# A change to a kernel

A Trainium2 kernel in Tile. Each change is traced through the code before it is run; then its result is given, and at the end why.

## The inputs

From the reference program:

~~~python
kernel_name = 'mk_conv_seq_d2_conv_nchw64_a5f704'
~~~

The reference program's inputs, by name, type and shape:

~~~text
x: float32 [8, 64, 64, 64]
L0_conv_wq: float32 [64, 64]
L0_conv_bq: float32 [64]
L0_conv_wk: float32 [64, 64]
L0_conv_bk: float32 [64]
L0_conv_wv: float32 [64, 64]
L0_conv_bv: float32 [64]
L1_conv_move1: float32 [1, 64, 1, 1]
L1_conv_w1: float32 [64, 64, 1, 1]
L1_conv_cb1: float32 [64]
L1_conv_gamma1: float32 [64]
L1_conv_beta1: float32 [64]
L1_conv_rm1: float32 [64]
L1_conv_rv1: float32 [64]
L1_conv_move3: float32 [1, 64, 1, 1]
L1_conv_w3: float32 [64, 64, 3, 3]
L1_conv_cb3: float32 [64]
L1_conv_gamma3: float32 [64]
L1_conv_beta3: float32 [64]
L1_conv_rm3: float32 [64]
L1_conv_rv3: float32 [64]
L1_conv_move5: float32 [1, 64, 1, 1]
L1_conv_w5: float32 [64, 64, 5, 5]
L1_conv_cb5: float32 [64]
L1_conv_gamma5: float32 [64]
L1_conv_beta5: float32 [64]
L1_conv_rm5: float32 [64]
L1_conv_rv5: float32 [64]
L1_conv_gw: float32 [64, 16]
L1_conv_gb: float32 [64]
~~~

## The kernel

This version passes the check below. Lines that stand in the diff are not repeated here, as marked.

~~~python
from contextlib import ExitStack
import concourse.bass as bass
import concourse.tile as tile
from concourse import mybir
from concourse._compat import with_exitstack
from concourse.masks import make_identity
F32 = mybir.dt.float32
BF16 = mybir.dt.bfloat16
I32 = mybir.dt.int32
AF = mybir.ActivationFunctionType
ALU = mybir.AluOpType
AX = mybir.AxisListType
PSUM = bass.MemoryType.PSUM
P = 128
C = 64
HH = 64
N = HH * HH
KS = (1, 3, 5)
QB = 512
NQ = N // QB
NK = N // P
# ... lines 22 to 30 stand in the diff
    of = out.rearrange("b c h w -> (b c) (h w)")
    img = [slice(0, C), slice(C, P)]
    cp = ctx.enter_context(tc.tile_pool(name="const", bufs=1))
# ... lines 34 to 40 stand in the diff
    ps_m = ctx.enter_context(tc.tile_pool(name="ps_m", bufs=2, space=PSUM))
    def m_tile(name):
        return ps_m.tile([P, QB], F32, tag="m", name=name)
    def load_x(name, rows):
        xt = xp.tile([P, N], F32, tag="x", name=f"x_{name}")
# ... lines 46 to 219 stand in the diff
            for h in range(2):
                for b in range(2):
                    nc.tensor.matmul(
                        ps[img[h], b, :],
                        self.x[img[b], bass.ds(j * P + h * H, H)],
                        self.q[qb][img[b], :],
                        start=True,
                        stop=neg is None,
                    )
            if neg is not None:
                for b in range(2):
                    nc.tensor.matmul(ps[:, b, :], ones[img[b], :], neg[img[b], :], start=False, stop=True)
            e = ep.tile([P, 2, QB], F32, tag="e", name=f"e_{self.name}_{qb}_{j}")
            nc.scalar.activation(e, ps, AF.Exp, scale=1.0 / 8.0)
            return e
        def weighted(self, qb, j, e):
            if j == 0:
                self.acc[qb] = ps_a.tile([P, 2, QB], F32, tag="acc", name=f"acc_{self.name}_{qb}")
            for b in range(2):
                for h in range(2):
                    nc.tensor.matmul(
                        self.acc[qb][img[b], h, :],
                        self.v[img[h], j, img[b]],
                        e[img[h], b, :],
                        start=(j == 0),
                        stop=(j == NK - 1),
                    )
        def summed(self, qb, j, e):
# ... lines 248 to 262 stand in the diff
            for b in range(2):
                nc.tensor.matmul(self.sums_p[img[b], :], ones[:, 0:C], es[:, b, :], start=True, stop=True)
        def reciprocals(self, qb, part):
            if part == 0:
# ... lines 267 to 319 stand in the diff
                nc.scalar.activation(self.s[qb], self.z[0], AF.Identity, bias=shift, scale=scale[:, 0:1])
                if qb == 0:
                    self.gap = self.tile(sm, "gap", 0, (P, NQ))
                return
            gap = dict(accum_out=self.gap[:, qb : qb + 1]) if n == 2 else {}
# ... lines 325 to 335 stand in the diff
            nc.vector.reciprocal(self.gt, self.gt)
        def store(self, qb, rows):
            s = self.s.pop(qb)
            nc.vector.scalar_tensor_tensor(s, s, self.gt, self.x2.pop(qb), ALU.mult, ALU.add)
            nc.sync.dma_start(out=of[rows, bass.ts(qb, QB)], in_=s)
    def rows_of(pr):
        return slice(pr * P, (pr + 1) * P)
# ... lines 343 to 417 stand in the diff
            at = plan(g)
            p = pairs[pr]
            for j in range(NK):
                new = (p, qb, j, p.scores(qb, j))
                if pending is not None:
                    pending[0].weighted(*pending[1:])
                    pending[0].summed(*pending[1:])
                for f, a in at.pop(j, ()):
                    f(*a)
                pending = new
# ... lines 428 to 450 stand in the diff
    nc.vector.tensor_scalar(nb_, nb_, 0.0, None, ALU.is_equal)
    pb = m_tile("pb")
    nc.tensor.matmul(pb[:, 0:1], ones, nb_, start=True, stop=True)
    good = sm.tile([P, 1], I32, tag="good", name="good")
    nc.vector.tensor_copy(good, pb[:, 0:1])
    n_good = nc.values_load(good[0:1, 0:1])
    with tc.If(n_good < P):
        neg = sm.tile([P, QB], F32, tag="neg", bufs=1, name="neg")
        nc.vector.memset(neg, 0.0)
        with tc.For_i(0, n_pairs * P, P) as row:
            rows = bass.ds(row, P)
# ... lines 462 to 482 stand in the diff
                for h in range(QB // P):
                    part = sm.tile([P, 2, NQ], F32, tag="part", name=f"part_{qb}_{h}")
                    for kb_ in range(NQ):
                        ps = ps_s.tile([P, 2, QB], F32, tag="s", name=f"px_{qb}_{h}_{kb_}")
                        for b in range(2):
                            nc.tensor.matmul(
                                ps[:, b, :],
                                p.q[qb][img[b], bass.ts(h, P)],
                                p.x[img[b], bass.ts(kb_, QB)],
                                start=True,
                                stop=True,
                            )
                        nc.vector.tensor_reduce(part[:, :, kb_], ps, AX.X, ALU.max)
                    nm = sm.tile([P, 2], F32, tag="nmx", name=f"nmx_{qb}_{h}")
                    nc.vector.tensor_reduce(nm, part, AX.X, ALU.max, negate=True)
                    pn = m_tile(f"pn_{qb}_{h}")
                    for b in range(2):
                        nc.tensor.matmul(
                            pn[C * b : C * b + 1, 0:P], nm[:, b : b + 1], ident, start=True, stop=True
                        )
                        nc.vector.tensor_copy(
                            neg[C * b : C * b + 1, bass.ts(h, P)], pn[C * b : C * b + 1, 0:P]
                        )
                for j in range(NK):
                    e = p.scores(qb, j, neg)
                    p.weighted(qb, j, e)
                    p.summed(qb, j, e)
                p.weighted_out(qb)
# ... lines 511 to 525 stand in the diff
def kernel(**inputs):
    import numpy as np
    import concourse.bacc as bacc
    from concourse.bass_utils import run_bass_kernel_spmd
    def twice(w):
        a, b = w.shape
        z = np.zeros((2 * a, 2 * b), w.dtype)
        z[:a, :b] = w
        z[a:, b:] = w
        return z
    def conv(name):
        return np.asarray(inputs["L1_conv_" + name])
    lin = {n: np.asarray(inputs["L0_conv_" + n]) for n in ("wq", "wk", "wv", "bq", "bv")}
    groups = 4
    cg = C // groups
    order = np.arange(C).reshape(cg, groups).T.reshape(C)
    gw, gb = conv("gw"), conv("gb")
    gate_w = np.zeros((C, C), gw.dtype)
    for new, old in enumerate(order):
        g = old // cg
        gate_w[g * cg : (g + 1) * cg, new] = gw[old]
# ... lines 547 to 552 stand in the diff
        "wk": twice(lin["wk"]),
        "wv": twice(lin["wv"].T),
        "vecs": np.concatenate([vecs, vecs], axis=0),
# ... lines 556 to 561 stand in the diff
    nc = bacc.Bacc("TRN2", target_bir_lowering=False, num_devices=1)
    args = [
        nc.dram_tensor(n, a.shape, mybir.dt.from_np(a.dtype), kind="ExternalInput").ap()
        for n, a in arrays.items()
    ]
    res = nc.dram_tensor("out", arrays["in_x"].shape, F32, kind="ExternalOutput").ap()
    with tile.TileContext(nc) as tc:
        conv_seq_kernel(tc, *args, res)
    r = run_bass_kernel_spmd(nc, [arrays], core_ids=[0])
    return r.results[0]["out"]
~~~

## The check

Each version is built for the chip and then run in the instruction-level simulator with its race detector on. The run must end, and the outputs must be finite and agree with the reference within bounds. A version can fail by a data race, a semaphore race, a deadlock, NaN or inf, wrong values, a read of memory that it has not written, or a refusal by the build. The simulator fills memory that was never written with NaN and refuses most reads of bytes that still belong to an earlier tile. Tile gives a tile its slot at its first write; tiles of one tag take their slots in the order in which the code first writes them, while other ready work may be reordered; a deadlock over slots is found when the kernel is built.

## Change 1, to the kernel above

~~~diff
--- before.py
+++ after.py
@@ -22,9 +22,11 @@
 ROWS = QB // HH
 H = C
 BN_EPS = 1e-5
+TAPS = [[(r, m) for r in range(k) for m in range((k + 1) // 2)] for k in KS]
+N_PAIRS = sum(len(t) for t in TAPS)
 LOW, HIGH = 1e-20, 1e20
 @with_exitstack
-def conv_seq_kernel(ctx, tc, x, wq, wk, wv, vecs, w1, w3, w5, gw, out):
+def conv_seq_kernel(ctx, tc, x, wq, wk, wv, vecs, w1, w3, w5, wt2, gw, out):
     nc = tc.nc
     n_pairs = x.shape[0] * x.shape[1] // P
     xf = x.rearrange("b c h w -> (b c) (h w)")
@@ -34,7 +36,7 @@
     xp = ctx.enter_context(tc.tile_pool(name="xp", bufs=2))
     bp = ctx.enter_context(tc.tile_pool(name="blocks", bufs=10))
     ep = ctx.enter_context(tc.tile_pool(name="ep", bufs=4))
-    fp = ctx.enter_context(tc.tile_pool(name="fp", bufs=2))
+    fp = ctx.enter_context(tc.tile_pool(name="fp", bufs=1))
     sm = ctx.enter_context(tc.tile_pool(name="small", bufs=2))
     ps_s = ctx.enter_context(tc.tile_pool(name="ps_s", bufs=2, space=PSUM))
     ps_a = ctx.enter_context(tc.tile_pool(name="ps_a", bufs=1, space=PSUM))
@@ -46,174 +48,239 @@
         for c in range(4):
             nc.sync.dma_start(out=xt[:, bass.ts(c, N // 4)], in_=xf[rows, bass.ts(c, N // 4)])
         return xt
-    xt = load_x("0", slice(0, P))
     wq_s = cp.tile([P, P], F32, tag="wq", name="wq_s")
     wk_s = cp.tile([P, P], F32, tag="wk", name="wk_s")
     wv_s = cp.tile([P, P], F32, tag="wv", name="wv_s")
     gw_s = cp.tile([P, P], F32, tag="gw", name="gw_s")
     vec = cp.tile([P, 21], F32, tag="vec", name="vec")
-    for t, src in ((wq_s, wq), (wk_s, wk), (wv_s, wv), (vec, vecs), (gw_s, gw)):
+    for t, src in ((wq_s, wq), (wk_s, wk), (vec, vecs), (wv_s, wv)):
         nc.scalar.dma_start(out=t, in_=src)
+    w_all = xp.tile([P, 35 * C], F32, tag="x", name="w_all")
+    w_two = xp.tile([P, N_PAIRS, 2, C], F32, tag="v", name="w_two")
+    xt = load_x("0", slice(0, P))
+    taps = [slice(0, C), slice(C, 10 * C), slice(10 * C, 35 * C)]
+    for n in (2, 1, 0):
+        for h in range(2):
+            nc.sync.dma_start(
+                out=w_all[img[h], taps[n]], in_=(w1, w3, w5)[n].rearrange("o i a b -> o (i a b)")
+            )
+    nc.sync.dma_start(out=w_two, in_=wt2)
+    nc.sync.dma_start(out=gw_s, in_=gw)
     move, cb, gamma = vec[:, 0:3], vec[:, 3:6], vec[:, 6:9]
     beta, rm, rv = vec[:, 9:12], vec[:, 12:15], vec[:, 15:18]
     bq_s, bv_s, gb_s = vec[:, 18:19], vec[:, 19:20], vec[:, 20:21]
+    ones = cp.tile([P, P], F32, tag="ones", name="ones")
+    nc.vector.memset(ones, 1.0)
     ident = cp.tile([P, P], F32, tag="ident", name="ident")
     make_identity(nc, ident)
-    ident_b = cp.tile([P, P], BF16, tag="identb", name="ident_b")
-    nc.vector.tensor_copy(ident_b, ident)
-    ones = cp.tile([P, P], F32, tag="ones", name="ones")
-    nc.vector.memset(ones, 1.0)
-    mm = cp.tile([P, P], F32, tag="mm", name="mm")
-    t = m_tile("mm_p")
-    nc.tensor.matmul(t[:, 0:P], wq_s, wk_s, start=True, stop=True)
-    nc.tensor.matmul(t[:, P : P + 1], wk_s, bq_s, start=True, stop=True)
-    nc.vector.tensor_copy(mm, t[:, 0:P])
-    kb = cp.tile([P, 1], F32, tag="kb", name="kb")
-    nc.vector.tensor_copy(kb, t[:, P : P + 1])
-    bv2 = cp.tile([P, 1], F32, tag="bv2", name="bv2")
-    nc.vector.tensor_scalar(bv2, bv_s, 2.0, None, ALU.mult)
-    ngb = cp.tile([P, 1], F32, tag="ngb", name="ngb")
-    nc.vector.tensor_scalar(ngb, gb_s, -1.0, None, ALU.mult)
     wu = cp.tile([P, P], F32, tag="wu", name="wu")
     nc.gpsimd.memset(wu, 0.0)
     bad = cp.tile([P, QB], F32, tag="bad", name="bad")
     nc.gpsimd.memset(bad, 0.0)
+    wt = [cp.tile([P, len(tp), 2, C], BF16, tag=f"wt{n}", name=f"wt{n}") for n, tp in enumerate(TAPS)]
+    for t in wt:
+        nc.gpsimd.memset(t, 0.0)
     pads = [k // 2 for k in KS]
     sy = [None] + [
         cp.tile([P, 2, HH + k - 1, HH + k - 1], BF16, tag=f"s{k}", name=f"s{k}") for k in KS[1:]
     ]
     for t in sy[1:]:
         nc.gpsimd.memset(t, 0.0)
-    wt = []
+    mm = cp.tile([P, P], F32, tag="mm", name="mm")
+    kb = cp.tile([P, 1], F32, tag="kb", name="kb")
+    bv2 = cp.tile([P, 1], F32, tag="bv2", name="bv2")
+    ngb = cp.tile([P, 1], F32, tag="ngb", name="ngb")
+    inv = cp.tile([P, 3], F32, tag="inv", name="inv")
+    def projections():
+        t = m_tile("mm_p")
+        nc.tensor.matmul(t[:, 0:P], wq_s, wk_s, start=True, stop=True)
+        nc.tensor.matmul(t[:, P : P + 1], wk_s, bq_s, start=True, stop=True)
+        nc.vector.tensor_copy(mm, t[:, 0:P])
+        nc.vector.tensor_copy(kb, t[:, P : P + 1])
+        nc.vector.tensor_scalar(bv2, bv_s, 2.0, None, ALU.mult)
+        nc.vector.tensor_scalar(ngb, gb_s, -1.0, None, ALU.mult)
+        nc.vector.tensor_scalar(inv, rv, BN_EPS, None, ALU.add)
+        nc.scalar.activation(inv, inv, AF.Sqrt)
     sf = cp.tile([P, 3], F32, tag="sf", name="sf")
-    taps = [slice(0, C), slice(C, 10 * C), slice(10 * C, 35 * C)]
-    w_all = xp.tile([P, 35 * C], F32, tag="v", name="w_all")
-    sg_all = xp.tile([C, 35 * C], BF16, tag="x", name="sg_all")
-    for n, (k, w) in enumerate(zip(KS, (w1, w3, w5))):
-        kk = k * k
-        ws, sg = w_all[:, taps[n]], sg_all[:, taps[n]].rearrange("p (k c) -> p k c", c=C)
-        for h in range(2):
-            nc.scalar.dma_start(out=ws[img[h]], in_=w.rearrange("o i a b -> o (i a b)"))
-        nm = sm.tile([P, 1], F32, tag="nm", name=f"nm{k}")
-        nc.vector.tensor_reduce(nm, ws, AX.X, ALU.add, negate=True)
-        nc.vector.tensor_scalar(nm, nm, 1.0 / (C * kk), None, ALU.mult)
-        nc.vector.tensor_reduce(sf[:, n : n + 1], ws, AX.X, ALU.add, apply_absolute_value=True)
-        nc.vector.tensor_scalar(sf[:, n : n + 1], sf[:, n : n + 1], 1.0 / (C * kk), None, ALU.mult)
-        nc.scalar.activation(
-            sg, ws[0:C].rearrange("p (c k) -> p k c", k=kk), AF.Sign, bias=nm[0:C]
+    nm = cp.tile([P, 3], F32, tag="nm", name="nm")
+    def weight_mean(n):
+        one = slice(n, n + 1)
+        nc.vector.tensor_reduce(nm[:, one], w_all[:, taps[n]], AX.X, ALU.add, negate=True)
+        nc.vector.tensor_scalar(nm[:, one], nm[:, one], 1.0 / (C * KS[n] ** 2), None, ALU.mult)
+    def weight_scale(n):
+        one = slice(n, n + 1)
+        nc.vector.tensor_reduce(
+            sf[:, one], w_all[:, taps[n]], AX.X, ALU.add, apply_absolute_value=True
         )
-        pairs = [(r, m) for r in range(k) for m in range((k + 1) // 2)]
-        wn = cp.tile([P, len(pairs), 2, C], BF16, tag=f"wt{k}", name=f"wt{k}")
-        nc.gpsimd.memset(wn, 0.0)
-        wt.append(wn)
-        for i0 in range(0, len(pairs), 4):
-            some = pairs[i0 : i0 + 4]
-            pt = m_tile(f"pt{k}_{i0}")
-            ptv = pt.rearrange("p (i b c) -> p i b c", b=2, c=C)
-            for i, (r, m) in enumerate(some):
-                for b in range(2):
-                    for s in range(2):
-                        if 2 * m + s < k:
-                            half = img[b if s == 0 else 1 - b]
-                            nc.tensor.matmul(
-                                ptv[half, i, b, :],
-                                sg[:, r * k + 2 * m + s, :],
-                                ident_b[0:C, 0:C],
-                                start=True,
-                                stop=True,
-                            )
-            for i, (r, m) in enumerate(some):
-                for b in range(2):
-                    halves = slice(0, P) if 2 * m + 1 < k else img[b]
-                    nc.vector.tensor_copy(wn[halves, i0 + i, b, :], ptv[halves, i, b, :])
-    inv = cp.tile([P, 3], F32, tag="inv", name="inv")
-    nc.vector.tensor_scalar(inv, rv, BN_EPS, None, ALU.add)
-    nc.scalar.activation(inv, inv, AF.Sqrt)
-    nc.vector.reciprocal(inv, inv)
-    nc.vector.tensor_tensor(inv, inv, gamma, ALU.mult)
+        nc.vector.tensor_scalar(sf[:, one], sf[:, one], 1.0 / (C * KS[n] ** 2), None, ALU.mult)
     scale = cp.tile([P, 3], F32, tag="scale", name="scale")
-    nc.vector.tensor_tensor(scale, inv, sf, ALU.mult)
     sh3 = cp.tile([P, 3], F32, tag="sh3", name="sh3")
-    nc.vector.tensor_tensor(sh3, cb, rm, ALU.subtract)
-    nc.vector.tensor_tensor(sh3, sh3, inv, ALU.mult)
-    nc.vector.tensor_tensor(sh3, sh3, beta, ALU.add)
     shift = cp.tile([P, 1], F32, tag="shift", name="shift")
-    nc.vector.tensor_reduce(shift, sh3, AX.X, ALU.add)
+    def norms():
+        nc.vector.reciprocal(inv, inv)
+        nc.vector.tensor_tensor(inv, inv, gamma, ALU.mult)
+        nc.vector.tensor_tensor(scale, inv, sf, ALU.mult)
+        nc.vector.tensor_tensor(sh3, cb, rm, ALU.subtract)
+        nc.vector.tensor_tensor(sh3, sh3, inv, ALU.mult)
+        nc.vector.tensor_tensor(sh3, sh3, beta, ALU.add)
+        nc.vector.tensor_reduce(shift, sh3, AX.X, ALU.add)
+    first_of = [0, len(TAPS[0]), len(TAPS[0]) + len(TAPS[1]), N_PAIRS]
+    diag = cp.tile([C, 3, C], F32, tag="diag", name="diag")
+    nmb = cp.tile([P, 3, C], F32, tag="nmb", name="nmb")
+    def mean_rows():
+        for n in range(3):
+            nc.vector.tensor_scalar(diag[:, n, :], ident[0:C, 0:C], nm[0:C, n : n + 1], None, ALU.mult)
+    def mean_rows_out():
+        pm = m_tile("nmb_p")
+        nc.tensor.matmul(
+            pm[:, 0 : 3 * C], ones[0:C, :], diag.rearrange("p n c -> p (n c)"), start=True, stop=True
+        )
+        nc.vector.tensor_copy(nmb, pm[:, 0 : 3 * C].rearrange("p (n c) -> p n c", c=C))
+    def centre(n):
+        ws = w_two[:, first_of[n] : first_of[n + 1]].rearrange("p t b c -> p (t b) c")
+        nc.vector.tensor_tensor(
+            ws, ws, nmb[:, n : n + 1, :].broadcast_to([P, 2 * len(TAPS[n]), C]), ALU.add
+        )
+    def weight_signs(n):
+        k, h = KS[n], KS[n] // 2
+        ws = w_two[:, first_of[n] : first_of[n + 1]].rearrange("p (r m) b c -> p r m b c", r=k)
+        wn = wt[n].rearrange("p (r m) b c -> p r m b c", r=k)
+        if h:
+            nc.scalar.activation(
+                wn[:, :, 0:h].rearrange("p r m b c -> p r (m b c)"),
+                ws[:, :, 0:h].rearrange("p r m b c -> p r (m b c)"),
+                AF.Sign,
+            )
+        for b in range(2):
+            nc.scalar.activation(wn[img[b], :, h, b, :], ws[img[b], :, h, b, :], AF.Sign)
     class Pair:
         def __init__(self, name, xt):
             self.name, self.x = name, xt
             self.v = xp.tile([P, NK, P], F32, tag="v", name=f"v_{name}")
             self.xs = sm.tile([P, 4], F32, tag="xs", name=f"xs_{name}")
             self.q, self.x2, self.s, self.y1, self.z, self.acc = {}, {}, {}, {}, {}, {}
-            self.es, self.r, self.eu = {}, {}, {}
+            self.es, self.r = {}, {}
         def tile(self, pool, tag, i, shape=(P, QB), dtype=F32):
             return pool.tile(list(shape), dtype, tag=tag, name=f"{tag}_{self.name}_{i}")
         def mean_part(self, c):
             nc.vector.tensor_reduce(self.xs[:, c : c + 1], self.x[:, bass.ts(c, N // 4)], AX.X, ALU.add)
-        def means(self):
-            xm = self.xm = self.tile(sm, "xm", 0, (P, 1))
-            nc.vector.tensor_reduce(xm, self.xs, AX.X, ALU.add)
-            nc.vector.tensor_scalar(xm, xm, 1.0 / N, None, ALU.mult)
-            pm = m_tile(f"pm_{self.name}")
-            nc.tensor.matmul(pm[:, 0:1], mm, xm, start=True, stop=True)
+        def mean_scores(self):
+            self.pm = m_tile(f"pm_{self.name}")
+            for c in range(4):
+                nc.tensor.matmul(
+                    self.pm[:, 0:1], mm, self.xs[:, c : c + 1], start=(c == 0), stop=(c == 3)
+                )
+        def mean_scores_out(self):
             self.mx = self.tile(sm, "mx", 0, (P, 1))
-            nc.vector.tensor_copy(self.mx, pm[:, 0:1])
-        def unary_weights(self):
+            nc.vector.tensor_scalar(self.mx, self.pm[:, 0:1], 1.0 / N, None, ALU.mult)
+        def value_weights(self):
+            wx = self.wx = self.tile(sm, "wx", 0, (P, C + 1))
+            for b in range(2):
+                nc.vector.tensor_copy(wx[img[b], 0:C], wv_s[img[b], img[b]])
+            nc.vector.tensor_tensor(wx[:, C : C + 1], self.mx, kb, ALU.add)
+        def values(self, g, unary=True):
+            pv = ps_s.tile([P, 2, QB], F32, tag="s", name=f"pv_{self.name}_{g}")
+            w = C + 1
+            for i in range(4):
+                for h in range(2):
+                    for b in range(2):
+                        nc.tensor.matmul(
+                            pv[img[h], b, i * w : (i + 1) * w],
+                            self.x[img[b], bass.ds((4 * g + i) * P + h * H, H)],
+                            self.wx[img[b], :],
+                            start=True,
+                            stop=True,
+                        )
+            pvv = pv[:, :, 0 : 4 * w].rearrange("p b (t c) -> p b t c", c=w)
+            nc.scalar.copy(
+                self.v[:, 4 * g : 4 * g + 4, :].rearrange("p t (b c) -> p b t c", b=2),
+                pvv[:, :, :, 0:C],
+            )
+            if unary:
+                if g == 0:
+                    self.eu = self.tile(sm, "eu", 0, (P, 2, NK))
+                nc.scalar.activation(
+                    self.eu[:, :, 4 * g : 4 * g + 4], pvv[:, :, :, C], AF.Exp
+                )
+        def unary_part(self, g):
+            t = self.tile(sm, "cl", g)
+            tv = t.rearrange("p (t b c) -> p b t c", b=2, c=C)
+            nc.vector.tensor_tensor(
+                tv,
+                self.v[:, 4 * g : 4 * g + 4, :].rearrange("p t (b c) -> p b t c", b=2),
+                self.eu[:, :, 4 * g : 4 * g + 4].unsqueeze(3).broadcast_to([P, 2, 4, C]),
+                ALU.mult,
+            )
+            if g == 0:
+                self.vu = t
+            else:
+                if g == 1:
+                    old, self.vu = self.vu, self.tile(fp, "vu", 0)
+                else:
+                    old = self.vu
+                nc.vector.tensor_tensor(self.vu, old, t, ALU.add)
+        def unary_sum(self):
+            su = self.tile(sm, "su2", 0, (P, 2))
+            nc.vector.tensor_reduce(su, self.eu, AX.X, ALU.add)
+            self.eub = self.tile(sm, "cl", "s")[:, 0:P]
+            for b in range(2):
+                nc.vector.tensor_scalar(self.eub[:, img[b]], ones[:, 0:C], su[:, b : b + 1], None, ALU.mult)
+        def unary_end(self):
+            po = self.po = m_tile(f"po_{self.name}")
+            for t in range(4):
+                nc.tensor.matmul(
+                    po[:, 0:1], self.vu[:, bass.ts(t, P)], ones[:, 0:1], start=(t == 0), stop=(t == 3)
+                )
+            nc.tensor.matmul(po[:, 1:2], self.eub, ones[:, 0:1], start=True, stop=True)
+        def unary_out(self):
+            su = self.tile(sm, "su", 0, (P, 1))
+            nc.vector.reciprocal(su, self.po[:, 1:2])
+            self.check(su, 1)
+            self.ou = self.tile(sm, "ou", 0, (P, 1))
+            nc.vector.scalar_tensor_tensor(self.ou, self.po[:, 0:1], su, bv2, ALU.mult, ALU.add)
+        def shifted_unary(self):
             u = self.tile(sm, "u", 0, (P, 1))
             nc.vector.tensor_tensor(u, self.mx, kb, ALU.add)
             for b in range(2):
                 nc.vector.tensor_scalar(wu[img[b], img[b]], ones[img[b], 0:C], u[img[b]], None, ALU.mult)
-            self.us = self.tile(sm, "us", 0, (P, NQ))
-            self.ux = self.tile(sm, "ux", 0, (P, NQ))
-        def unary_logits(self, nb):
-            pu = m_tile(f"pu_{self.name}_{nb}")
-            nc.tensor.matmul(pu, wu, self.x[:, bass.ts(nb, QB)], start=True, stop=True)
-            self.pu = pu
-            return pu
-        def unary_exp(self, nb, bias=0.0):
-            self.eu[nb] = self.tile(fp, "eu", nb)
-            nc.scalar.activation(
-                self.eu[nb], self.pu, AF.Exp, bias=bias, accum_out=self.us[:, nb : nb + 1]
-            )
-        def unary_sum(self, nb):
-            junk = self.tile(fp, "junk", nb)
-            nc.vector.scalar_tensor_tensor(
-                junk, self.eu.pop(nb), 1.0, self.x[:, bass.ts(nb, QB)], ALU.mult, ALU.mult,
-                accum_out=self.ux[:, nb : nb + 1],
-            )
-        def unary_end(self, checked):
-            su = self.tile(sm, "su", 0, (P, 1))
+            us = self.tile(sm, "us", 0, (P, NQ))
+            ux = self.tile(sm, "ux", 0, (P, NQ))
+            um = self.tile(sm, "um", 0, (P, NQ))
+            def logits(nb, again):
+                pu = m_tile(f"pu_{self.name}_{nb}_{again}")
+                nc.tensor.matmul(pu, wu, self.x[:, bass.ts(nb, QB)], start=True, stop=True)
+                return pu
+            for nb in range(NQ):
+                nc.vector.tensor_reduce(um[:, nb : nb + 1], logits(nb, 0), AX.X, ALU.max)
+            top = self.tile(sm, "top", 0, (P, 1))
+            nc.vector.tensor_reduce(top, um, AX.X, ALU.max, negate=True)
+            for nb in range(NQ):
+                one = slice(nb, nb + 1)
+                eu = self.tile(sm, "cl", f"e{nb}")
+                nc.scalar.activation(eu, logits(nb, 1), AF.Exp, bias=top, accum_out=us[:, one])
+                nc.vector.scalar_tensor_tensor(
+                    eu, eu, 1.0, self.x[:, bass.ts(nb, QB)], ALU.mult, ALU.mult, accum_out=ux[:, one]
+                )
+            su = self.tile(sm, "su", 1, (P, 1))
             xu = self.tile(sm, "xu", 0, (P, 1))
-            nc.vector.tensor_reduce(su, self.us, AX.X, ALU.add)
-            nc.vector.tensor_reduce(xu, self.ux, AX.X, ALU.add)
+            nc.vector.tensor_reduce(su, us, AX.X, ALU.add)
+            nc.vector.tensor_reduce(xu, ux, AX.X, ALU.add)
             nc.vector.reciprocal(su, su)
             nc.vector.tensor_tensor(xu, xu, su, ALU.mult)
-            if checked:
-                self.check(su, 1)
-            po = m_tile(f"po_{self.name}")
+            po = m_tile(f"pw_{self.name}")
             nc.tensor.matmul(po[:, 0:1], wv_s, xu, start=True, stop=True)
             self.ou = self.tile(sm, "ou", 0, (P, 1))
             nc.vector.tensor_tensor(self.ou, po[:, 0:1], bv2, ALU.add)
         def check(self, r, w):
-            cl = fp.tile([P, QB], F32, tag="cl", name="cl")
+            cl = fp.tile([P, QB], F32, tag="ck", bufs=1, name="ck")
             nc.gpsimd.tensor_scalar(cl[:, 0:w], r, HIGH, LOW, ALU.min, ALU.max)
             nc.gpsimd.tensor_tensor(cl[:, 0:w], r, cl[:, 0:w], ALU.subtract)
             nc.gpsimd.tensor_tensor(bad[:, 0:w], bad[:, 0:w], cl[:, 0:w], ALU.add)
-        def values(self, g):
-            self.pv = m_tile(f"pv_{self.name}_{g}")
-            for i in range(4):
-                nc.tensor.matmul(
-                    self.pv[:, bass.ts(i, P)], self.x[:, bass.ts(4 * g + i, P)], wv_s, start=True, stop=True
-                )
-        def values_out(self, g):
-            nc.scalar.copy(
-                self.v[:, 4 * g : 4 * g + 4, :], self.pv.rearrange("p (t c) -> p t c", c=P)
-            )
         def queries(self, qb):
             self.pq = m_tile(f"pq_{self.name}_{qb}")
             nc.tensor.matmul(self.pq, mm, self.x[:, bass.ts(qb, QB)], start=True, stop=True)
         def queries_out(self, qb):
-            self.q[qb] = self.tile(fp, "q", qb)
+            self.q[qb] = self.tile(sm, "q", qb)
             nc.vector.tensor_scalar(self.q[qb], self.pq, self.mx, None, ALU.subtract)
         def scores(self, qb, j, neg=None):
             ps = ps_s.tile([P, 2, QB], F32, tag="s", name=f"ps_{self.name}_{qb}_{j}")
@@ -248,15 +315,14 @@
             if j == 0:
                 self.first = e
             elif j == 1:
-                self.es[qb] = self.tile(fp, "es", qb, (P, 2, QB))
+                self.es[qb] = self.tile(sm, "es", qb, (P, 2, QB))
                 nc.vector.tensor_tensor(self.es[qb], self.first, e, ALU.add)
             else:
                 nc.vector.tensor_tensor(self.es[qb], self.es[qb], e, ALU.add)
         def weighted_out(self, qb):
             acc = self.acc[qb]
-            self.acc[qb] = self.tile(fp, "o", qb)
-            nc.scalar.copy(self.acc[qb], acc[:, 0, :])
-            nc.vector.tensor_tensor(self.acc[qb], acc[:, 1, :], self.acc[qb], ALU.add)
+            self.acc[qb] = self.tile(fp, "o", qb, (P, 2, QB))
+            nc.scalar.copy(self.acc[qb], acc)
         def sums(self, qb):
             self.sums_p = m_tile(f"su_{self.name}_{qb}")
             es = self.es.pop(qb)
@@ -267,53 +333,57 @@
                 self.r[qb] = self.tile(fp, "r", qb)
             c = bass.ts(part, P)
             nc.vector.reciprocal(self.r[qb][:, c], self.sums_p[:, c])
-        def finish(self, qb, checked):
-            if checked:
-                self.check(self.r[qb], QB)
-            x2 = self.x2[qb] = self.tile(bp, "x2", qb)
-            nc.vector.tensor_tensor(x2, self.acc.pop(qb), self.r.pop(qb), ALU.mult)
+        def added(self, qb):
+            self.x2[qb] = self.tile(bp, "x2", qb)
+            nc.vector.tensor_tensor(self.x2[qb], self.acc[qb][:, 0, :], self.acc[qb][:, 1, :], ALU.add)
+        def finish(self, qb, cols=slice(0, QB)):
+            x2 = self.x2[qb][:, cols]
+            nc.vector.tensor_tensor(x2, x2, self.r[qb][:, cols], ALU.mult)
             nc.vector.scalar_tensor_tensor(
-                x2, x2, self.ou, self.x[:, bass.ts(qb, QB)], ALU.add, ALU.add
+                x2, x2, self.ou, self.x[:, bass.ts(qb, QB)][:, cols], ALU.add, ALU.add
             )
+        def check_block(self, qb):
+            self.check(self.r[qb], QB)
         def signs(self, qb):
-            self.y1[qb] = sm.tile([P, QB], BF16, tag="y1", bufs=3, name=f"y1_{self.name}_{qb}")
+            self.y1[qb] = sm.tile([P, QB], BF16, tag="y1", bufs=4, name=f"y1_{self.name}_{qb}")
             nc.scalar.activation(self.y1[qb], self.x2[qb], AF.Sign, bias=move[:, 0:1])
-        def signs_wide(self, qb, n):
+        def signs_wide(self, qb, n, r0=0, r1=ROWS):
             pad, w = pads[n], HH + KS[n] - 1
-            rows = slice(qb * ROWS + pad, (qb + 1) * ROWS + pad)
+            rows = slice(qb * ROWS + r0 + pad, qb * ROWS + r1 + pad)
             flat = sy[n].rearrange("p b h w -> p b (h w)")
             a, z = rows.start * w, rows.stop * w
             for b in range(2):
                 nc.scalar.activation(
                     sy[n][img[b], b, rows, pad : pad + HH],
-                    self.x2[qb][img[b]].rearrange("p (h w) -> p h w", w=HH),
+                    self.x2[qb][img[b], r0 * HH : r1 * HH].rearrange("p (h w) -> p h w", w=HH),
                     AF.Sign,
                     bias=move[img[b], n : n + 1],
                 )
             for b in range(2):
                 nc.sync.dma_start(out=flat[img[1 - b], b, a - 1 : z - 1], in_=flat[img[b], b, a:z])
-        def conv(self, qb, n, part=0, parts=1):
-            k = KS[n]
-            if part == 0:
-                self.z[n] = m_tile(f"z{n}_{self.name}_{qb}")
-            if k == 1:
+        def conv(self, qb, n, z):
+            self.z[n] = z
+            for b in range(2):
+                if n == 0:
+                    nc.tensor.matmul(z[img[b], :], wt[0][:, 0, b, :], self.y1[qb], start=True, stop=True)
+            if n == 0:
+                return
+            for i, (r, m) in enumerate(TAPS[n]):
                 for b in range(2):
                     nc.tensor.matmul(
-                        self.z[n][img[b], :], wt[0][:, 0, b, :], self.y1[qb], start=True, stop=True
-                    )
-                return
-            taps = [(r, m) for r in range(k) for m in range((k + 1) // 2)]
-            each = len(taps) // parts
-            for i in range(part * each, (part + 1) * each):
-                r, m = taps[i]
-                for b in range(2):
-                    nc.tensor.matmul(
-                        self.z[n][img[b], :].rearrange("p (h w) -> p h w", w=HH),
+                        z[img[b], :].rearrange("p (h w) -> p h w", w=HH),
                         wt[n][:, i, b, :],
                         sy[n][:, b, bass.ds(qb * ROWS + r, ROWS), 2 * m : 2 * m + HH],
                         start=(i == 0),
-                        stop=(i == len(taps) - 1),
+                        stop=(i == len(TAPS[n]) - 1),
                     )
+        def convs(self, qb, pool, tag):
+            self.conv(qb, 0, m_tile(f"z0_{self.name}_{qb}"))
+            z = pool.tile([P, 2, QB], F32, tag=tag, name=f"z_{self.name}_{qb}")
+            self.conv(qb, 1, z[:, 0, :])
+            self.conv(qb, 2, z[:, 1, :])
+            for n in range(3):
+                self.conv_out(qb, n)
         def conv_out(self, qb, n):
             if n == 0:
                 self.s[qb] = self.tile(bp, "sb", qb)
@@ -325,11 +395,12 @@
             nc.vector.scalar_tensor_tensor(
                 self.s[qb], self.z[n], scale[:, n : n + 1], self.s[qb], ALU.mult, ALU.add, **gap
             )
+        def gate_mean(self):
+            self.ga = self.tile(sm, "ga", 0, (P, 1))
+            nc.vector.tensor_reduce(self.ga, self.gap, AX.X, ALU.add)
         def gate(self):
-            g = self.tile(sm, "g", 0, (P, 1))
-            nc.vector.tensor_reduce(g, self.gap, AX.X, ALU.add)
             pg = m_tile(f"pg_{self.name}")
-            nc.tensor.matmul(pg[:, 0:1], gw_s, g, start=True, stop=True)
+            nc.tensor.matmul(pg[:, 0:1], gw_s, self.ga, start=True, stop=True)
             self.gt = self.tile(sm, "gt", 0, (P, 1))
             nc.scalar.activation(self.gt, pg[:, 0:1], AF.Exp, bias=ngb, scale=-1.0 / N)
             nc.vector.tensor_scalar(self.gt, self.gt, 1.0, None, ALU.add)
@@ -343,75 +414,85 @@
     def attend(pairs):
         pending = None
         n_blocks = n_pairs * NQ
+        def block(g):
+            return pairs[g // NQ], g % NQ
         def plan(g):
             at = {}
             def put(i, f, *a):
                 at.setdefault(i, []).append((f, a))
             pr, qb = divmod(g, NQ)
-            me = pairs[pr] if pr < n_pairs else None
-            if 1 <= g <= n_blocks:
-                p, b = pairs[(g - 1) // NQ], (g - 1) % NQ
-                put(1, p.weighted_out, b)
-                put(2, p.sums, b)
+            def nx():
+                return pairs[pr + 1]
+            if g >= 1:
+                p, b = block(g - 1)
+                put(0, p.weighted_out, b)
+            if qb == 3 and pr >= 1:
+                put(0, pairs[pr - 1].gate)
+            if qb == 4 and pr + 1 < n_pairs:
+                put(0, lambda: nx().mean_scores())
+                put(0, lambda: nx().mean_scores_out())
+                put(1, lambda: nx().value_weights())
+            if qb == 0 and pr >= 1 or g == 1:
+                put(0, pairs[g // NQ].unary_end)
+                put(2, pairs[g // NQ].unary_out)
+            if g == 2:
+                put(0, mean_rows_out)
+            if g + 1 < n_blocks:
+                if qb < NQ - 1:
+                    put(0, pairs[pr].queries, qb + 1)
+                    put(0, pairs[pr].queries_out, qb + 1)
+                else:
+                    put(0, lambda: nx().queries(0))
+                    put(0, lambda: nx().queries_out(0))
+            if g >= 3:
+                put(0, block(g - 3)[0].convs, block(g - 3)[1], ps_a, "acc")
+            if g >= 1:
+                put(0, p.sums, b)
+                put(2, p.added, b)
                 for part in range(4):
                     put(3 + part, p.reciprocals, b, part)
-                put(7, p.finish, b, True)
+                put(7, p.finish, b)
+                put(8, p.check_block, b)
                 put(9, p.signs, b)
                 put(10, p.signs_wide, b, 1)
-                put(11, p.signs_wide, b, 2)
-            if g >= 2:
-                p, b = pairs[(g - 2) // NQ], (g - 2) % NQ
-                put(16, p.conv, b, 0)
-                put(18, p.conv_out, b, 0)
-                put(18, p.conv, b, 1)
-                put(21, p.conv_out, b, 1)
-                for part in range(3):
-                    put(20 + 2 * part, p.conv, b, 2, part, 3)
-                put(26, p.conv_out, b, 2)
-                if b == NQ - 1:
-                    put(28, p.gate)
-            if qb == 2 and 1 <= pr < n_pairs:
+                put(12, p.signs_wide, b, 2)
+            if qb == 2 and pr >= 1:
+                put(20, pairs[pr - 1].gate_mean)
+            if qb == 3 and pr >= 1:
                 for i in range(NQ):
-                    put(1 + 3 * i, pairs[pr - 1].store, i, rows_of(pr - 1))
-            if me is None:
-                return at
-            if g + 1 < n_blocks:
-                p, b = pairs[(g + 1) // NQ], (g + 1) % NQ
-                if p is not None:
-                    put(26, p.queries, b)
-                    put(29, p.queries_out, b)
-                else:
-                    put(26, lambda: pairs[pr + 1].queries(0))
-                    put(29, lambda: pairs[pr + 1].queries_out(0))
-            if pr == 0 and qb == 0:
-                put(0, me.unary_weights)
-                for nb in range(NQ):
-                    put(2 + 3 * nb, me.unary_logits, nb)
-                    put(2 + 3 * nb, me.unary_exp, nb)
-                    put(4 + 3 * nb, me.unary_sum, nb)
-                put(30, me.unary_end, True)
-            elif qb == 0:
-                put(14, me.unary_end, True)
+                    put(4 + 3 * i, pairs[pr - 1].store, i, rows_of(pr - 1))
+            if g == 0:
+                for i in range(NQ):
+                    put(max(4 * i - 1, 0), pairs[0].values, i)
+                    put(4 * i + 1, pairs[0].unary_part, i)
+                put(31, pairs[0].unary_sum)
+                for i, n in enumerate((2, 1, 0)):
+                    put(8 + 8 * i, weight_mean, n)
+                    put(12 + 8 * i, weight_scale, n)
+            if g == 1:
+                put(10, norms)
+                put(11, mean_rows)
+            if g == 2:
+                for n in range(3):
+                    put(12 + 5 * n, centre, n)
+                    put(14 + 5 * n, weight_signs, n)
             if pr + 1 < n_pairs:
-                def nx():
-                    return pairs[pr + 1]
                 if qb == 1:
                     def begin():
                         pairs[pr + 1] = Pair(str(pr + 1), load_x(str(pr + 1), rows_of(pr + 1)))
-                    put(0, begin)
+                    put(1, begin)
                 if qb == 3:
                     for c in range(4):
-                        put(13 + 4 * c, lambda c=c: nx().mean_part(c))
-                    put(28, lambda: nx().means())
-                    put(30, lambda: nx().unary_weights())
+                        put(14 + 4 * c, lambda c=c: nx().mean_part(c))
                 if qb >= 4:
                     for h in range(2):
-                        nb = 2 * (qb - 4) + h
-                        put(8 + 6 * h, lambda nb=nb: nx().unary_logits(nb))
-                        put(8 + 6 * h, lambda nb=nb: nx().unary_exp(nb))
-                        put(12 + 6 * h, lambda nb=nb: nx().unary_sum(nb))
-                        put(28 + 2 * h, lambda nb=nb: nx().values(nb))
-                        put(29 + 2 * h, lambda nb=nb: nx().values_out(nb))
+                        i = 2 * (qb - 4) + h
+                        put(14 + 8 * h, lambda i=i: nx().values(i))
+                        put(17 + 8 * h, lambda i=i: nx().unary_part(i))
+                    if qb == NQ - 1:
+                        put(28, lambda: nx().unary_sum())
+            if g == n_blocks - 1:
+                put(24, lambda: pairs[-1].convs(NQ - 3, ps_s, "s"))
             return at
         for g in range(n_blocks):
             pr, qb = divmod(g, NQ)
@@ -428,23 +509,35 @@
             assert not at, at.keys()
         pending[0].weighted(*pending[1:])
         pending[0].summed(*pending[1:])
-        for g in range(n_blocks, n_blocks + 2):
-            at = plan(g)
-            for i in sorted(at):
-                for f, a in at[i]:
-                    f(*a)
+        p, b = pairs[-1], NQ - 1
+        p.weighted_out(b)
+        p.sums(b)
+        p.added(b)
+        half = ROWS // 2
+        for h in range(2):
+            for part in (2 * h, 2 * h + 1):
+                p.reciprocals(b, part)
+            p.finish(b, bass.ts(h, QB // 2))
+            for n in (2, 1):
+                p.signs_wide(b, n, h * half, (h + 1) * half)
+        p.signs(b)
+        p.check_block(b)
+        p.convs(b - 1, ps_a, "acc")
+        p.convs(b, ps_s, "s")
+        p.gate_mean()
+        p.gate()
         for i in range(NQ):
-            pairs[-1].store(i, rows_of(n_pairs - 1))
+            p.store(i, rows_of(n_pairs - 1))
     with tc.manual_schedule():
+        projections()
         first = Pair("0", xt)
         for c in range(4):
             first.mean_part(c)
-        first.means()
+        first.mean_scores()
+        first.mean_scores_out()
         first.queries(0)
         first.queries_out(0)
-        for g in range(NQ):
-            first.values(g)
-            first.values_out(g)
+        first.value_weights()
         attend([first] + [None] * (n_pairs - 1))
     nb_ = sm.tile([P, 1], F32, tag="nb", name="nb")
     nc.vector.tensor_reduce(nb_, bad, AX.X, ALU.add, apply_absolute_value=True)
@@ -462,21 +555,12 @@
             p = Pair("g", load_x("g", rows))
             for c in range(4):
                 p.mean_part(c)
-            p.means()
-            p.unary_weights()
-            um = sm.tile([P, NQ], F32, tag="um", name="um")
-            for nb in range(NQ):
-                nc.vector.tensor_reduce(um[:, nb : nb + 1], p.unary_logits(nb), AX.X, ALU.max)
-            top = sm.tile([P, 1], F32, tag="top", name="top")
-            nc.vector.tensor_reduce(top, um, AX.X, ALU.max, negate=True)
-            for nb in range(NQ):
-                p.unary_logits(nb)
-                p.unary_exp(nb, bias=top)
-                p.unary_sum(nb)
-            p.unary_end(False)
+            p.mean_scores()
+            p.mean_scores_out()
+            p.value_weights()
+            p.shifted_unary()
             for g in range(NQ):
-                p.values(g)
-                p.values_out(g)
+                p.values(g, unary=False)
             for qb in range(NQ):
                 p.queries(qb)
                 p.queries_out(qb)
@@ -511,15 +595,15 @@
                 p.sums(qb)
                 for part in range(4):
                     p.reciprocals(qb, part)
-                p.finish(qb, False)
+                p.added(qb)
+                p.finish(qb)
             for qb in range(NQ):
                 for n in (1, 2):
                     p.signs_wide(qb, n)
             for qb in range(NQ):
                 p.signs(qb)
-                for n in range(3):
-                    p.conv(qb, n)
-                    p.conv_out(qb, n)
+                p.convs(qb, ps_a, "acc")
+            p.gate_mean()
             p.gate()
             for qb in range(NQ):
                 p.store(qb, rows)
@@ -547,6 +631,17 @@
     cols = [conv(f"{n}{k}").reshape(C) for n in ("move", "cb", "gamma", "beta", "rm", "rv") for k in KS]
     cols += [lin["bq"], lin["bv"], gb[order]]
     vecs = np.stack(cols, axis=1)
+    taps2 = np.zeros((2, C, N_PAIRS, 2, C), lin["wq"].dtype)
+    t = 0
+    for n, k in enumerate(KS):
+        w = conv(f"w{k}").transpose(2, 3, 1, 0)
+        for r, m in TAPS[n]:
+            for b in range(2):
+                for s in range(2):
+                    if 2 * m + s < k:
+                        taps2[s ^ b, :, t, b] = w[r, 2 * m + s]
+            t += 1
+    taps2 = taps2.reshape(P, N_PAIRS, 2, C)
     arrays = {
         "x": np.asarray(inputs["x"]),
         "wq": twice(lin["wq"]),
@@ -556,6 +651,7 @@
         "w1": conv("w1"),
         "w3": conv("w3"),
         "w5": conv("w5"),
+        "wt2": taps2,
         "gw": twice(gate_w),
     }
     arrays = {f"in_{n}": np.ascontiguousarray(a) for n, a in arrays.items()}
~~~

### Trace

1. The hunks, in the diff's order.
 - Constants `TAPS`, `N_PAIRS` and the input `wt2`; pool `fp` drops to `bufs=1`.
 - Setup: `w_all` (tag "x") and `w_two` (tag "v") borrow `xp` slots, signs are taken from `w_two` directly, and the preparation becomes functions.
 - `Pair`: `values` uses `ps_s` tag "s" and also produces unary logits; `q`, `es`, `cl` move to `sm`; `check` gets tag "ck".
 - `weighted_out` copies both banks of `acc` to "o"; `added` allocates `x2`; `convs` uses one "m" tile and one two-bank tile.
 - `plan`: convolutions lag three blocks, gate and stores move to `qb == 3`, and a new tail follows the loop.
 - Guarded branch: `shifted_unary`. Host: `taps2`.

2. Does `w_two` hold what `weight_signs` reads? N_PAIRS = 1 + 6 + 15 = 22, so a row is 22·2·64·4 = 11264 bytes, inside the 16384-byte "v" slot. `taps2[s ^ b, :, t, b]` puts tap s in half b or 1−b, as the removed `half = img[b if s == 0 else 1 - b]` did. For m < h both halves are signed. For m = h only `img[b]` is signed, and the other half keeps the memset zero. `centre` also moves the zero entries of `w_two`, but those are never signed. `nmb` is `ones` times a diagonal of `nm`, which gives the negative mean per output channel. The values agree.

3. Are the `xp` slots free in time? "x": `w_all` and `x_0` fill both. `x_1` comes at g = 1, j = 1, and the last `w_all` read is `weight_scale` at g = 0, j = 28. "v": `w_two` and `v_0`, then `v_1` at g = 4, j = 14, while the last read of `w_two` is at g = 2, j = 24. `x_2` at g = 9 follows `finish` of block 7 at g = 8, j = 7. All are released earlier in code order.

4. `values`: row half b writes bank b, column half h writes partitions `img[h]`, and the width is 4·65 = 260 columns. Each bank therefore sees one row tile, which matters because the Trainium skill's page on PSUM says different row tiles must not write one bank together. `weighted` reads `v[img[h], j, img[b]]`, the layout that `v` was given. In `unary_end` the second `start=True` clears bits in the bank only after column 0 has finished accumulating, so the sum stays.

5. "m", two slots, at g = 1, j = 0: `po_0` is held until j = 2, `pq` is read at once, and `su` is held until j = 6. `su` can use the slot of `pq` from the free pool. At g = 8 `z0` also passes through that one slot. In "acc", `weighted_out` reads the old tile, `convs` takes and empties the slot, and the next `acc` starts at j = 1. No cycle arises in either tag.

6. Shared `sy`: pair 1's block 0 is written at g = 9, j = 10, in rows 0 to 7 plus the pad. Pair 0's block 7 is convolved at g = 10 and reads from row 56. They are disjoint. In the tail, `signs_wide` of block 7 precedes `convs(b - 1)`, so the halo is present.

7. Is SBUF full? `fp` fell from 32 KiB (seven tags, two slots) to 10 KiB, and `sm` gained 16 KiB for `q`, `es` and `cl`. "y1", `diag`, `nmb`, `wx` and `eu` add about 3.5 KiB. The net is a decrease against the passing version.

8. `bp` has `bufs=10`, and `x2` is one of its tags. The first write is now `nc.vector.tensor_tensor(self.x2[qb], ...)` in `added`, placed by `put(2, p.added, b)`. The last read is in `store`, through `self.x2.pop(qb)`, placed by `put(4 + 3 * i, pairs[pr - 1].store, ...)` under `qb == 3`. Nothing else gives a slot back. The count, for two or more pairs:
 - g = 1 to 8, j = 2: pair 0's blocks 0 to 7 take 8 slots. None is stored.
 - g = 9, j = 2: pair 1's block 0, 9 slots.
 - g = 10, j = 2: pair 1's block 1, 10 slots, all in use.
 - g = 11, j = 2: pair 1's block 2 needs an eleventh slot. The first store of pair 0 stands at j = 4 of the same block.

9. Does the former plan meet the same bound? There `x2` was allocated in `finish` at j = 7, and stores ran at `qb == 2` from j = 1. At g = 10, j = 7 the tenth tile was taken after two stores had already been issued, so ten slots were enough. The new plan moved the stores a block later and the allocation from j = 7 to j = 2. Had the allocation stayed at j = 7, the stores at j = 4 and 7 would have come before it.

10. Can the store overtake `added`? Both are on `nc.vector`, and the Trainium skill describes that queue as strict FIFO. In the emitted order `added` of block 2 precedes `store(0)`, whose read of pair 0's `x2` would free the slot. The code is inside `with tc.manual_schedule():`, which by its name keeps the written order; its definition is not printed. If so, `added` waits for a release behind itself on its own engine. A scheduler free to advance other ready work could issue `store(0)` first, since its `gt` comes from `gate` at j = 0 and needs nothing of `added`. That is the remaining doubt.

11. Other tags, briefly. "sb" peaks at 9 at g = 11, j = 0. "o" is written at j = 0 and read at j = 2. "r" lives from j = 3 to j = 8 with one slot. "y1" holds at most 4. "cl" has two live at `unary_part(1)`, then fewer. "q" and "es" need two. Each is released earlier in code order.

12. Weighing: arithmetic, layouts, banks and the other tags hold. The one place that does not is tag "x2", where eleven tiles are live by code order against ten slots, with the freeing read later on the same engine. The forecast is a slot deadlock found at the build, certain if the manual schedule keeps code order and there are at least two pairs.

Verdict before the run: it deadlocks (chance of passing: 30 in 100).

### Result

The version deadlocked.

~~~text
DeadlockException: Deadlock detected!
Tile x2_1_2_5688 (needed by I-5689, InstTensorTensor from kernel.py::338) is waiting for a slot of tag 'x2' of pool 'blocks' (bufs=10); all of that tag's slots are held by x2_0_0_816, x2_0_1_1246, x2_0_2_1725, x2_0_3_2207, x2_0_4_2719, x2_0_5_3230, x2_0_6_3741, x2_0_7_4271, x2_1_0_4745, x2_1_1_5212.
Tile e_1_3_6_5737 (needed by I-5738, InstActivation from kernel.py::300) is waiting for a slot of tag 'e' of pool 'ep' (bufs=4); all of that tag's slots are held by e_1_3_2_5680, e_1_3_3_5695, e_1_3_4_5709, e_1_3_5_5724.
If the tiles on a line above must be live at the same time, raise bufs= for their tag or give some of them another tag.
  line 664, in kernel: with tile.TileContext(nc) as tc:
~~~

## Trying a fix

Step 8 found it: x2_1_2 is its eleventh tile, and the ten holders x2_0_0 to x2_1_1 are those it counts. The waiting e_1_3_6 likely follows from the stalled vector queue. Storing from j = 1, after `gate` at j = 0, frees a slot before `added`.

~~~diff
--- before.py
+++ after.py
@@ -461,5 +461,5 @@
             if qb == 3 and pr >= 1:
                 for i in range(NQ):
-                    put(4 + 3 * i, pairs[pr - 1].store, i, rows_of(pr - 1))
+                    put(1 + 3 * i, pairs[pr - 1].store, i, rows_of(pr - 1))
             if g == 0:
                 for i in range(NQ):
~~~

At g = 11 the store of pair 0's block 0 now precedes `added` at j = 2, so tag x2 peaks at ten. Later blocks allocate one tile each while several stores free theirs. No space is added. The vector queue meets the gate's result sooner, but its producers stand at j = 0 and do not need `added`. The chief doubt is a second fault that the build stopped short of, in the new tail or guarded branch. Chance of passing: 83 in 100.

The patched version passed the check.

The run confirms the slot order: with `put(1 + 3 * i, ...)` the version builds and passes; it was not run on a chip. This cures the fault and keeps ten slots. It gives up part of the distance between `gate` and the first store: one iteration remains of four. The forecast's "its producers stand at j = 0" is not exact: `gate` does, but `gate_mean` stands at j = 20 of the block before. Its "Later blocks allocate one tile each while several stores free theirs" is false: all eight stores stand at j = 1 to 22 of g = 11 itself, and the blocks after it allocate without a store until the next pair's stores, again with at most ten live.

## Why change 1 failed

A tile's first write waits for a free slot, and under a manual schedule the read that would free one may not stand behind that write on an in-order queue. The FIFO rule for VectorE is the Trainium skill's; the slot count is the code's. Before the change, `finish` allocated at j = 7 and `store` ran from j = 1 at `qb == 2`, so two stores preceded the tenth tile.

On a chip. The build stops while the instructions are being ordered, so no program exists and nothing reaches a chip.

The trace in hindsight. The cause was reached, in step 8, and the message names the same holders and the same waiting tile.

Step 9 is false in "the stores at j = 4 and 7 would have come before it". At j = 7 `plan` lists `finish` before `store`, so an allocation left there would follow only the store of j = 4; one freed slot is still enough for that tile.

The results settle step 10's doubt: no reordering moved a store ahead of `added`. The patched version passes with the store placed first in the code.

Step 11 overcounts in `"q" and "es" need two`: "q" needs two, but an "es" tile is first written by `summed` in iteration j = 2 of its block and last read by `sums` at j = 0 of the next, so by code order one is live at a time. Step 6 gives j = 10 for the write of pair 1's block 0, which holds for `sy[1]` only: `put(12, p.signs_wide, b, 2)` writes `sy[2]` at j = 12, and the rows are still disjoint. Neither touches the verdict.

To carry over. When a change moves a tile's first write earlier or its last read later under a manual schedule, recount the live tiles of that tag at each new allocation against `bufs`, and check whether the freeing read is queued behind the allocating write on the same engine, or waits for that write through another engine.
